# A change to a kernel

A Trainium2 kernel in raw Bass. Each change is traced through the code before it is run; then its result is given, and at the end why.

## The inputs

From the reference program:

~~~python
kernel_name = 'mk_adaln_d2_jaxref_r4_6ee579'
~~~

The reference program's inputs, by name, type and shape:

~~~text
L0_attn_x: float32 [4, 1024, 256]
L0_attn_wq: float32 [256, 256]
L0_attn_wk: float32 [256, 256]
L0_attn_wv: float32 [256, 256]
L0_ffn_w_gate: float32 [704, 256]
L0_ffn_w_up: float32 [704, 256]
L0_ffn_w_down: float32 [256, 704]
L0_c: float32 [4, 256]
L0_wmod: float32 [256, 1536]
L1_attn_W_attn: float32 [512, 256]
L1_attn_alpha: float32 []
L1_attn_beta: float32 []
L1_attn_gamma: float32 []
L1_ffn_ln1_g: float32 [256]
L1_ffn_ln1_b: float32 [256]
L1_ffn_ln2_g: float32 [256]
L1_ffn_ln2_b: float32 [256]
L1_ffn_Wq: float32 [256, 256]
L1_ffn_bq: float32 [256]
L1_ffn_Wk: float32 [256, 256]
L1_ffn_bk: float32 [256]
L1_ffn_Wv: float32 [256, 256]
L1_ffn_bv: float32 [256]
L1_ffn_Wp: float32 [256, 256]
L1_ffn_bp: float32 [256]
L1_ffn_gate_W: float32 [256, 8]
L1_ffn_gate_b: float32 [8]
L1_ffn_exp_W1: float32 [8, 256, 1024]
L1_ffn_exp_b1: float32 [8, 1024]
L1_ffn_exp_W2: float32 [8, 1024, 256]
L1_ffn_exp_b2: float32 [8, 256]
L1_c: float32 [4, 256]
L1_wmod: float32 [256, 1536]
~~~

## The kernel

This version passes the check below. Parts that the changes do not touch are left out, as marked.

~~~python
from collections import namedtuple
from contextlib import ExitStack
import concourse.bass as bass
from concourse import mybir
F32 = mybir.dt.float32
BF16 = mybir.dt.bfloat16
I32 = mybir.dt.int32
U32 = mybir.dt.uint32
ALU = mybir.AluOpType
ACT = mybir.ActivationFunctionType
AX = mybir.AxisListType
P = 128
B, T, D = 4, 1024, 256
TT = T // P
KC = D // P
BANK = 512
# ... lines 17 to 24 left out
NHEAD, HD = 16, 16
HG = 4
# ... lines 27 to 39 left out
NSTACK = 2
# ... lines 41 to 54 left out
NE, HID = 8, 1024
HC = HID // P
NTT = B * TT
TILES = 2 * NTT + NE - 1
EARLY = 16
REG = B * T + P
DUMMY = NE * REG
MW = 5
Job = namedtuple("Job", "eng name args cost lag after kind banks frees")
def job(eng, name, *args, cost, after=(), lag=0.15, kind="", banks="", frees=None):
    return Job(eng, name, args, cost, lag, after, kind, banks, frees)
def turned_jobs(name, n, after, cost=0.62):
    jobs = []
# ... lines 68 to 72 left out
    jobs = [job("act", "cs", cost=0.3, kind="silu", after=[("wmod_in", 0)])]
# ... lines 74 to 91 left out
    jobs = [job("sp", "x_in", n, cost=3.7, lag=3.0 if n else 2.2, after=[("mod_store",)] * (n == 0) + [("sums_out", n - 1, 3), ("alpha", n - 1, 3)] * (n > 0) + [("base_out", n - 3)] * (n > 2)
                + [("values", 2 * GROUPS * (n - 2) + GROUPS - 1)] * (n > 1))]
    for half in range(2):
        jobs.append(job("dve", "stats1", n, half, cost=1.5 + 0.7 * half, after=[("x_in", n) if n else ("x0_in",)]))
    jobs.append(job("pool", "root_l", n, 0, cost=2.9, after=[("stats1", n, 1)]))
    for half in range(2):
# ... lines 98 to 124 left out
    jobs = [job("pool", "root_l", n, 1, cost=2.2, after=[("gated0", n, TT - 1)])]
# ... lines 126 to 133 left out
def ffn_jobs(n):
    jobs = []
    for s in range(TT + 3):
        t = s
        if t < TT:
# ... lines 139 to 145 left out
            jobs.append(job("pool", "hidden_d", n, t, cost=3.3, after=[("hidden_b", n, t)] + [("turn_h", n, t - 2, 1)] * (t > 1)))
        t = s - 2
        if 0 <= t < TT:
            for k in range(2):
                jobs.append(job("pe", "turn_h", n, t, k, cost=0.46 - 0.22 * k, after=[("hidden_d", n, t)], kind="f32", banks="side"))
                jobs.append(job("act", "turn_h_out", n, t, k, cost=0.62, after=[("turn_h", n, t, k)]
                                + [("down", n, t - 2)] * (t > 1), frees=("turn_h", n, t, k)))
            jobs.append(job("pe", "down", n, t, cost=2.6, after=[("turn_h_out", n, t, 1)] + [("wturn_out", 2, 1)] * (n == 0 and t == 0), kind="f32", banks="side"))
            jobs.append(job("dve", "ffn_out", n, t, cost=1.6 + 0.7 * (t == TT - 1), after=[("down", n, t)], frees=("down", n, t)))
    return jobs
def split_jobs(i, name, after):
    n, jobs = i // 2, []
    for u in range(8):
        jobs.append(job("pe", name, n, u, cost=1.72, after=after(u % 2), kind="f32", banks="side"))
# ... lines 160 to 164 left out
        jobs.append(job("sp", "split_out", i, u, cost=1.4, lag=3.0, after=[("split_c", i, u)]))
    return jobs
# ... lines 167 to 173 stand in the diff
    for f in range(4):
        jobs.append(job("pe", "sums", n, f, cost=1.6, after=[("prefix", n), ("qk1", n, 7)], kind="f32", banks="side"))
        jobs.append(job("dve", "sums_out", n, f, cost=1.15, after=[("sums", n, f)] + [("sums_add", n, f - 2)] * (f > 1),
                        frees=("sums", n, f)))
        jobs.append(job("pool", "alpha", n, f, cost=2.9, after=[("lng", n, 3)]))
        jobs.append(job("pool", "sums_add", n, f, cost=1.45, after=[("sums_out", n, f)]))
    return jobs
def middle_jobs(b):
    last = GROUPS * 2 * b + GROUPS - 1
    jobs = [job("dve", "stats3", b, half, cost=1.5 + 0.7 * half, after=[("norm_add", last, half), ("sums_add", b, 3), ("alpha", b, 3)]
                + [("ln5", b - 1, 3)] * (b > 0)) for half in range(2)]
    jobs.append(job("pool", "root_c", b, 0, cost=2.2, after=[("stats3", b, 1)]))
    for i in range(4):
        jobs.append(job("dve", "ln3", b, i, cost=2.6 + 0.7 * (i == 3), after=[("root_c", b, 0), ("modc_in", b), ("values", last)]))
    jobs.append(job("pool", "root_c", b, 1, cost=2.9, after=[("ln3", b, 3)]))
    for i in range(2):
        jobs.append(job("act", "ln4", b, i, cost=1.75, after=[("root_c", b, 1)] + [("turny_out", b - 1, 3), ("base", b - 1, 3), ("route", b - 1)] * (b > 0) + [("early_tiles",)] * (b == B - 1)))
    jobs += turned_jobs("turnc", b, lambda half: [("ln4", b, half)], 0.83)
    jobs += split_jobs(2 * b + 1, "qk2", lambda half: [("turnc_out", b, 2 * half + 1)])
    for f in range(4):
        jobs.append(job("pe", "vc", b, f, cost=1.75, after=[("turnc_out", b, 3)], kind="f32", banks="side"))
        jobs.append(job("act", "vc_out", b, f, cost=0.65, after=[("vc", b, f)], frees=("vc", b, f)))
    return jobs
def last_jobs(b):
    end = GROUPS * (2 * b + 1) + GROUPS - 1
    jobs = [job("pool", "add_h", b, q, cost=1.45, after=[("ln4", b, 1)]) for q in range(4)]
    jobs += turned_jobs("turny", b, lambda half: [("norm", end, half)] + [("v0", b + 2, 3)] * (b + 2 < B)
                        + [("qk1", b + 1, 7)] * (b + 2 == B), 0.83)
    for f in range(4):
        jobs.append(job("pe", "proj", b, f, cost=1.75, after=[("turny_out", b, 2 * (f // 2) + 1)], kind="f32", banks="side"))
        jobs.append(job("dve", "proj_out", b, f, cost=1.75 + 0.7 * (f == 3), after=[("proj", b, f), ("add_h", b, 3)],
                        frees=("proj", b, f)))
        jobs.append(job("pool", "base", b, f, cost=2.9, after=[("proj_out", b, f)]))
    jobs.append(job("sp", "base_out", b, cost=0.1, lag=5.0, after=[("base", b, 3)]))
    if b + 1 < B:
        jobs.append(job("sp", "modc_in", b + 1, cost=0.1, lag=5.0, after=[("base", b, 3)]))
# ... lines 210 to 215 stand in the diff
    jobs.append(job("pe", "count", b, cost=0.6, after=[("top2", b)], kind="f32", banks="side"))
# ... lines 217 to 242 stand in the diff
        jobs.append(job("dve", "wcopy", j, cost=0.4, after=[("consts_in",), ("early_tiles",)] + [("gelu", j - 2, 1)] * (j > 1)))
    def up(j):
        for k in range(2):
            jobs.append(job("pe", "up", j, k, cost=1.9, after=[("xcopy", j), ("w1_in", j)], kind="f32", banks="side"))
            jobs.append(job("act", "gelu", j, k, cost=1.55, kind="gelu", after=[("up", j, k), ("wcopy", j)] + [("dn", j - 2)] * (j > 1), frees=("up", j, k)))
    def down(j):
        jobs.append(job("pe", "dn", j, cost=3.6, after=[("gelu", j, 1)], kind="f32", banks="side"))
# ... lines 250 to 256 stand in the diff
        weights(j)
    up(0)
    gain(0)
    for j in range(EARLY):
        if j + 2 < EARLY:
            get(j + 2)
            turn(j + 2)
            weights(j + 2)
        if j + 1 < EARLY:
            up(j + 1)
        down(j)
        if j + 1 < EARLY:
            gain(j + 1)
    return jobs
def maxima_jobs(gg):
    i, g = divmod(gg, GROUPS)
    ready = [("split_out", i, u) for u in range(4 * (g // 2) + 4)]
    if gg >= NSTACK:
        ready.append(("score", gg - NSTACK, NSTEP - 1, HG - 1))
    if i % 2 and g == 1:
        ready.append(("vc", i // 2, 3))
    jobs = [job("sp", "stack", gg, cost=1.9, lag=4.6, after=ready)]
    for half in range(CHUNKS):
# ... lines 280 to 292 left out
    jobs = []
# ... lines 294 to 311 left out
    jobs = [job("pool", "values", gg, cost=2.4, after=values)]
    for n, (qc, kt) in enumerate(STEPS):
        off = max(0, kt * P - qc * BANK)
        after = [("exp", gg, n, HG - 1), ("values", gg)]
# ... lines 316 to 329 left out
SPARE = {"wide": (6, 7), "score": (), "max": (6, 7), "side": (0, 1, 2, 3, 4), "pair": (0, 1, 2, 3)}
# ... lines 331 to 335 left out
def urgency(lanes):
    after, jobs = {}, []
    for lane, each in enumerate(lanes):
# ... lines 339 to 348 left out
    before = {}
# ... lines 350 to 353 left out
    cost = {key: WEIGHTS[lane] * j.cost for key, j, lane in jobs}
    lag = {key: j.lag for key, j, _ in jobs}
# ... lines 356 to 369 left out
class Flow:
# ... lines 371 to 373 left out
        self.at = [{eng: 0 for eng in ENGINES} for _ in lanes]
# ... lines 375 to 377 left out
        self.kind = {"pe": "f32", "act": "exp"}
        self.bank, self.full, self.free, self.before = {}, {}, {}, {}
# ... lines 380 to 385 left out
        jobs, at = self.lanes[lane][eng], self.at[lane][eng]
        return jobs[at] if at < len(jobs) else None
    def banks_for(self, j, now):
# ... lines 389 to 391 left out
        spare = [bank for bank in SPARE[j.banks] if self.may_lend(bank, j)]
# ... lines 393 to 416 left out
        at = self.free_at[j.eng]
# ... lines 418 to 430 left out
        at = self.earliest(j)
        key = (j.name, *j.args)
        cost = j.cost
# ... lines 434 to 489 left out
    lanes.append(sum((middle_jobs(b) for b in range(B)), []))
    lanes.append(sum((attention0_jobs(n) + rounding_jobs(n) + ffn_jobs(n) + tokens_jobs(n) for n in range(B)), []))
    lanes.append(sum((last_jobs(b) for b in range(B)), []))
# ... lines 493 to 496 left out
def build(nc, A, out):
    ctx = ExitStack()
    with ctx:
        def sb(name, shape, dt=F32):
            return ctx.enter_context(nc.sbuf_tensor(name, shape, dt))
        def sem(name):
            return ctx.enter_context(nc.semaphore(name))
# ... lines 504 to 520 left out
        zero = sb("zero", [P, HG * HD])
# ... lines 522 to 529 left out
        yT = sb("yT", [P, BANK])
# ... lines 531 to 535 left out
        tokf = sb("tokf", [P, TT])
        reg0 = sb("reg0", [P, NE])
        run_n = sb("run_n", [P, NE])
        used = sb("used", [P, NE])
        te_i = sb("te_i", [P, TILES], I32)
        row_i = sb("row_i", [P, TILES], I32)
# ... lines 542 to 566 left out
        def over(name, shape, at, dt=F32):
# ... lines 568 to 604 left out
        def rest_of(i, u):
            if u % QF < 2:
                return split_in[i % 2][0][:, u % QF]
            return yT[:] if i % 2 else split1_r[:]
        hTc = nc.alloc_sbuf_tensor_at("hTc", [P, KC, T], F32, offset=qs_at[1])
# ... lines 610 to 612 left out
        def later(name, shape, dt=F32, at=None):
            size = 2 if dt == BF16 else 4
            for n in shape[1:]:
                size *= n
            where = place[0] if at is None else at
            if at is None:
                place[0] += (size + 31) // 32 * 32
            return nc.alloc_sbuf_tensor_at(name, shape, dt, offset=where)
        W2s = later("W2s", [P, NE, HC, D])
        w1c = later("w1c", [P, 2, KC, HID])
        xg = later("xg", [P, 2, D])
        xgT = later("xgT", [P, 2, D])
# ... lines 625 to 631 stand in the diff
        b2s = later("b2s", [P, NE, D])
        assert place[0] <= qs_at[1]
        def scratch(at, *shape):
            size = 1
            for n in shape:
                size *= n
            part = v[:].rearrange("p t d -> p (t d)")[:, at:at + size]
            if len(shape) == 2:
                part = part.rearrange("p (a b) -> p a b", b=shape[1])
            return part
        hot1, hot2, hot, tot, scan_a, scan_b = (scratch(TT * NE * k, TT, NE) for k in range(6))
        which = scratch(384, TT, 2)
        slot_f = scratch(400, 2, TT)
# ... lines 645 to 652 stand in the diff
        cmp_u = scratch(640 + NE * NTT + (TILES - EARLY) * NE, TILES - EARLY, NE)
        iota_l = scratch(640 + NE * NTT + 2 * (TILES - EARLY) * NE, TILES - EARLY)
        fill = yT[:, 0:32 * MW].rearrange("p (a k) -> p a k", k=MW)
        ps = ctx.enter_context(nc.psum_tensor("ps", [P, 8, BANK], F32))
# ... lines 657 to 674 left out
        quant_t, quant_c = er_flat[:, 0:WG * D], er_flat[:, WG * D:2 * WG * D]
        mod_rows = er[:].rearrange("p a n -> p (a n)")[:, 0:(2 * MODS + 2) * D].rearrange("p (m d) -> p m d", d=D)
# ... lines 677 to 684 stand in the diff
        s_wld = [sem(f"ffn_weight{m}_in") for m in range(3)]
        s_wq = sem("ffn_weight_quantised")
        s_ct = sem("c_in")
        s_wm = [sem(f"wmod{k}_in") for k in range(3)]
# ... lines 689 to 711 left out
        s_stack = [[sem(f"stack{n}_half{k}_in") for k in range(CHUNKS)] for n in range(NSTACK)]
# ... lines 713 to 715 left out
        s_min = [sem(f"maximum{k}_in") for k in range(CHUNKS)]
# ... lines 717 to 731 left out
        s_flat = sem("rows_made")
        s_bout = sem("base_stored")
        s_braw = sem("expert_bias_in")
        s_fill = sem("rows_filled")
# ... lines 736 to 739 left out
        s_route = sem("route_made")
        s_wdiff = sem("logits_subtracted")
# ... lines 742 to 748 stand in the diff
        s_w1c = sem("expert_w1_copied")
        s_y2, s_yo = sem("expert_out_summed"), sem("expert_out_scaled")
# ... lines 751 to 753 left out
        FILLS = NE + 3
# ... lines 755 to 762 left out
        def filled(eng, *key):
            eng.wait_ge(s_full, ORDER.full[key])
            return ORDER.bank[key]
# ... lines 766 to 774 left out
        LATE = TILES - EARLY
# ... lines 776 to 787 left out
        def _(sp):
# ... lines 789 to 851 left out
            def split_out(i, u):
# ... lines 853 to 855 left out
                for at, first, n in ((0, 0, NPART), (NPART, 1 - k, 2), (NPART + 2, part_at(k, 0), 1)):
                    sp.dma_start(dst[:, at:at + n], parts[:, first:first + n]).then_inc(s_pout[i % 2][u % 4], 16)
            def stack(gg):
                i, g = divmod(gg, GROUPS)
                w, slot = HG * HD, gg % NSTACK
# ... lines 861 to 866 left out
                for half in range(CHUNKS):
                    for k, dst in ((0, qs[slot]), (1, ks[slot])):
                        sp.dma_start(dst[0:STACK, half],
                                     parts_d[i % 2, k, half, g * w:(g + 1) * w].rearrange("(g d) n t -> (d n) g t", d=HD))\
                          .then_inc(s_stack[slot][half], 16)
# ... lines 872 to 876 left out
            def base_out(b):
                sp.wait_ge(s_base, 4 * b + 4)
                if b == 0:
                    sp.wait_ge(s_fill, 16 * FILLS)
                sp.dma_start(acc_d[b * T:(b + 1) * T].rearrange("(t p) d -> p t d", p=P), x[b % 3][:]).then_inc(s_bout, 16)
            def w2_in(e):
                if e == 0:
                    filled(sp, "vc", B - 1, 3)
# ... lines 885 to 891 stand in the diff
                sp.dma_start(b2s[:].rearrange("p e d -> p (e d)"),
                             A["b2"].rearrange("e d -> (e d)").partition_broadcast(P)).then_inc(s_const2, 16)
                sp.dma_start(gb4[:], mod_d[:, (MODS + GB) * D:(MODS + GB + 1) * D].partition_broadcast(P))\
                  .then_inc(s_const2, 16)
            def at(table, j, top):
                return sp.value_load(table[0:1, bass.ds(j, 1)] if not isinstance(j, int) else table[0:1, j:j + 1],
                                     min_val=0, max_val=top)
            def w1_load(e, k):
                sp.dma_start(w1c[:, k], A["W1"][bass.ds(e, 1)].rearrange("o (c p) n -> p (o c) n", p=P)).then_inc(s_w1[k], 16)
            def w1_in(j):
                if j >= 2:
# ... lines 903 to 944 stand in the diff
                e = at(te_i, i + EARLY, NE - 1)
                if n >= 2:
                    sp.wait_ge(s_mid, i * 2 - 2)
                w1_load(e, n % 2)
            def sp_step(i, half, n):
                if not isinstance(i, int) or i + 1 < LATE:
                    x_next(i + 1, n + 1)
                w1_next(i, n)
            x_next(0, 0)
            steps(sp, sp_step)
            sp.wait_ge(s_put, 16 * TILES)
            sp.dma_start(out.rearrange("b (q t) d -> (b q) (t d)", q=P // B),
                         acc_d[0:B * T].rearrange("(p t) d -> p (t d)", p=P)).then_inc(s_fin, 16)
            sp.wait_ge(s_fin, 16)
        @block.gpsimd
        def _(pool):
# ... lines 961 to 968 left out
            pool.memset(zero[:], 0.0)
            pool.memset(downto[:], 1.0)
            pool.memset(vg[:], 0.0)
            pool.iota(cg[:], [[P, TT]], base=1, channel_multiplier=1, allow_small_or_imprecise_dtypes=True)
            pool.drain()
            for m in (ident, identb):
                pool.affine_select(out=m[:], in_=m[:], compare_op=ALU.not_equal, fill=1.0, base=0,
                                   pattern=[[-1, P]], channel_multiplier=1)
            pool.affine_select(out=upto[:], in_=upto[:], compare_op=ALU.is_ge, fill=0.0, base=0,
                               pattern=[[1, P]], channel_multiplier=-1)
            pool.affine_select(out=downto[:], in_=downto[:], compare_op=ALU.is_ge, fill=0.0, base=0,
                               pattern=[[-1, P]], channel_multiplier=1)
            for g in range(2):
                pool.memset(vg[:, g, :, :, HD:HD + 1], 1.0)
            pool.affine_select(out=mask_q[:], in_=mask_q[:], compare_op=ALU.is_ge, fill=NEG, base=0,
                               pattern=[[-1, P]], channel_multiplier=1)
            pool.affine_select(out=mask_k[:], in_=mask_k[:], compare_op=ALU.is_ge, fill=NEG, base=0,
                               pattern=[[1, P]], channel_multiplier=-1)
            pool.drain().then_inc(s_const, 1)
            pool.memset(fill, 0.0)
            pool.iota(iota_e[:], [[1, NE]], base=0, channel_multiplier=0, allow_small_or_imprecise_dtypes=True)
            pool.iota(iota_n[:], [[P, NTT]], base=0, channel_multiplier=0, allow_small_or_imprecise_dtypes=True)
            pool.iota(tokf[:], [[P, TT]], base=0, channel_multiplier=1, allow_small_or_imprecise_dtypes=True)
            pool.iota(reg0[:], [[REG, NE]], base=-1, channel_multiplier=0, allow_small_or_imprecise_dtypes=True)
# ... lines 993 to 999 stand in the diff
            pool.drain().then_inc(s_one, 1)
            def root(lane, count, shifted):
# ... lines 1002 to 1006 left out
                if shifted:
                    pool.tensor_tensor(shift[:, lane], mv[:, lane, :, 0], rstd[:, lane], ALU.mult)
                    pool.drain()
                    pool.tensor_tensor(shift[:, lane], zero[:, 0:TT], shift[:, lane], ALU.subtract)
                    pool.drain()
                pool.sem_inc(s_rstd[lane], 1)
            def root_l(n, k):
                root(0, 3 * n + k, k == 0)
            def root_c(b, k):
                root(1, 3 * b + k, k == 1)
            def gate_v(n, f):
# ... lines 1018 to 1021 left out
                pool.tensor_tensor(pair, pair, mod_a[:, GA0].unsqueeze(1).broadcast_to([P, 2, D]), ALU.mult).then_inc(s_gv, 1)
            def mask0(n, j):
# ... lines 1024 to 1026 left out
            def round_d(n, half):
# ... lines 1028 to 1036 left out
            def hidden_d(n, t):
# ... lines 1038 to 1097 left out
            def add_h(b, q):
# ... lines 1099 to 1101 left out
                pool.tensor_tensor(ht, ht, rows[:, 2].unsqueeze(1).broadcast_to([P, 2, D]), ALU.add)
                pool.drain().then_inc(s_addh, 1)
            def base(b, f):
                pool.wait_ge(s_proj, 4 * b + f + 1)
                xt, y = x[b % 3][:, 2 * f:2 * f + 2], v[:, 2 * f:2 * f + 2]
                pool.tensor_tensor(y, h[b % 2][:, 2 * f:2 * f + 2], mod_c[:, GB1].unsqueeze(1).broadcast_to([P, 2, D]), ALU.mult)
# ... lines 1108 to 1110 left out
            def send(b, t):
                if t == 0:
                    pool.wait_ge(s_route, b + 1)
                    if b == 0:
# ... lines 1115 to 1129 stand in the diff
            def put(j):
                pool.wait_ge(s_yo, j + 1)
                if j:
                    pool.wait_ge(s_put, 16 * j)
# ... lines 1134 to 1140 stand in the diff
            batches_end(pool)
            def put_late(i, n):
# ... lines 1143 to 1149 stand in the diff
            def silu_c():
                act.wait_ge(s_ct, 16 * 5)
# ... lines 1152 to 1172 left out
            def ln4(b, half):
                if half == 0:
# ... lines 1175 to 1178 left out
                    if b == B - 1:
                        act.wait_ge(s_tab, 1)
# ... lines 1181 to 1269 left out
            def products_copy(gg, qc):
                if gg == 0 and qc == 0:
                    act.wait_ge(s_fill, 16 * FILLS)
                act.wait_ge(s_av, PIECES * gg + HG * (max(n for n in range(NSTEP) if STEPS[n][0] == qc) + 1))
                if gg or qc:
                    filled(act, "turn_p", gg - (qc == 0), (qc - 1) % CHUNKS)
                act.copy(yT[:], ps[:, YB]).then_inc(s_yT, 1)
# ... lines 1277 to 1303 left out
            def x_copy(i, half, n):
                act.wait_ge(s_tx, i + 1)
                act.copy(xgT[:, n % 2], ps[:, 4 + n % 2, 0:D]).then_inc(s_xTc, 1)
            def gelu(i, n):
                k = n % 2
                act.wait_ge(s_w1c, i + (EARLY + 1))
# ... lines 1310 to 1325 left out
        def _(dve):
# ... lines 1327 to 1473 left out
                if t == TT - 1:
                    moments(0)
# ... lines 1476 to 1482 stand in the diff
                dve.wait_ge(s_split[i % 2], 8 * (i // 2) + u + 1)
                r = rest_of(i, u)
# ... lines 1485 to 1523 left out
            def ln5(b, i):
# ... lines 1525 to 1527 left out
                dve.drain().then_inc(s_flat, 1)
            def top2(b):
                bank = filled(dve, "gate", b)
                dve.tensor_tensor(lg, ps[:, bank, 0:TT * NE].rearrange("p (t e) -> p t e", e=NE),
                                  gate_b[:].unsqueeze(1).broadcast_to([P, TT, NE]), ALU.add).then_inc(s_read["dve"], 1)
# ... lines 1533 to 1549 left out
            def route(b):
# ... lines 1551 to 1562 left out
                incl, spare = a_, b_
                full = [P, TT, NE]
                dve.tensor_tensor(spare, incl, tot, ALU.subtract)
                dve.drain()
                dve.tensor_tensor(spare, spare, seen, ALU.add).then_inc(s_read["dve"], 1)
                dve.drain()
                dve.tensor_tensor(spare, spare, run_n[:].unsqueeze(1).broadcast_to(full), ALU.add)
                dve.drain()
                for one in (hot1, hot2):
                    dve.tensor_tensor(one, one, spare, ALU.mult)
                dve.tensor_tensor(run_n[:], run_n[:], incl[:, TT - 1], ALU.add)
                dve.wait_ge(s_chance, b + 1)
                dve.tensor_scalar(wt[:, 1], wdiff, 1.0, None, ALU.add)
                dve.tensor_scalar(toki, tokf[:], float(b * T), None, ALU.add)
                dve.drain()
                for n, one in enumerate((hot1, hot2)):
                    dve.tensor_reduce(slot_f[:, n], one, AX.X, ALU.add)
                dve.reciprocal(wt[:, 0], wt[:, 1])
# ... lines 1581 to 1587 stand in the diff
                    dve.tensor_copy(mt[:, :, n, b], wt[:, n])
                    if b:
                        dve.tensor_scalar(mt[:, :, n, b - 1], wt[:, n], 0.0, None, ALU.mult)
                    dve.tensor_copy(mt[:, :, n, MW - 1].bitcast(I32), toki)
                dve.drain().then_inc(s_route, 1)
            def running(a_):
                b_ = cum_a
                d = 1
                while d < NE:
# ... lines 1597 to 1599 left out
                    a_, b_ = b_, (cum_b if b_ is cum_a else cum_a)
                    d *= 2
                return a_
            def counted(below):
                dve.tensor_tensor(count_n, run_n[:], reg0[:], ALU.subtract)
                dve.drain()
                if below:
                    dve.tensor_scalar(count_n, count_n, -float(below), None, ALU.add)
# ... lines 1608 to 1613 left out
            def table(cum, at, n, start, numbers):
# ... lines 1615 to 1633 left out
                dve.tensor_scalar(row_i[:, at:at + n], row_f[:, 0:n], float(start), None, ALU.add)
                dve.drain().then_inc(s_tab, 1)
            def early_tiles():
                counted(P - 1)
                cum = running(ntile)
                dve.tensor_scalar(cum, cum, float(EARLY), None, ALU.min)
# ... lines 1640 to 1643 left out
                dve.tensor_tensor(first, cum, used[:], ALU.subtract)
                dve.tensor_scalar(place_of, reg0[:], 1.0, None, ALU.add)
                dve.drain()
                dve.scalar_tensor_tensor(out=place_of, in0=first, scalar=-float(P), in1=place_of, op0=ALU.mult, op1=ALU.add)
                dve.drain()
                table(cum, 0, EARLY, 0, iota_n[:, 0:EARLY])
            def late_tiles():
                dve.tensor_copy(iota_l[:, 0:NTT], iota_n[:])
# ... lines 1652 to 1660 stand in the diff
                dve.drain()
                dve.scalar_tensor_tensor(out=place_of, in0=first, scalar=-float(P), in1=place_of, op0=ALU.mult, op1=ALU.add)
                dve.drain()
                dve.scalar_tensor_tensor(out=place_of, in0=used[:], scalar=float(P), in1=place_of, op0=ALU.mult, op1=ALU.add)
                dve.drain()
                table(cum, EARLY, LATE, DUMMY, iota_l)
            def expert(j):
                return dve.value_load(te_i[0:1, bass.ds(j, 1)] if not isinstance(j, int) else te_i[0:1, j:j + 1],
                                      min_val=0, max_val=NE - 1)
            def w_copy(e, k):
                return dve.tensor_copy(b1c[:, k], b1_col[:, bass.ds(e, 1)].rearrange("p o c -> p (o c)"))
            def shares(k, slot):
                dve.tensor_scalar(share[:, k], gb4[:, 0], mt_in[:, slot, 0:1], None, ALU.mult)
                for b in range(1, B):
                    dve.drain()
                    dve.scalar_tensor_tensor(out=share[:, k], in0=gb4[:, b], scalar=mt_in[:, slot, b:b + 1], in1=share[:, k],
                                             op0=ALU.mult, op1=ALU.add)
                dve.drain()
            def y_scaled(e, k, bank, sign):
                dve.tensor_tensor(yo[:, k], ps[:, bank, 0:D], b2s[:, bass.ds(e, 1)].rearrange("p o d -> p (o d)"),
# ... lines 1681 to 1683 left out
            def wcopy(j):
                if j == 0:
                    dve.wait_ge(s_tab, 1)
                    dve.wait_ge(s_const2, 32)
                if j >= 2:
# ... lines 1689 to 1695 stand in the diff
                    dve.wait_ge(s_put, 16 * (j - 1))
                y_scaled(expert(j), j % 2, filled(dve, "dn", j), s_read["dve"])
            def max_out(gg, half, which):
# ... lines 1699 to 1702 left out
                else:
                    row = ps[:, bank] if w * n <= BANK else bank2(bank)
                    part = row[:, 0:w * n].rearrange("p (g n) -> p g n", n=w)
                units = mcol[:, gg % 2, half].rearrange("p (g t) -> p g t", g=HG)[:, heads[0]:heads[-1] + 1, qt % 4]
# ... lines 1707 to 1721 left out
            def normalise(gg, qc):
# ... lines 1723 to 1732 left out
                for t in range(4):
                    mm = dve.tensor_tensor(out_of[:, t].rearrange("p (g d) -> p g d", d=HD), prod[:, t, :, 0:HD],
                                           rinv4[:, t].unsqueeze(2).broadcast_to([P, HG, HD]), ALU.mult)
# ... lines 1736 to 1741 left out
            dve_jobs = {"wquant": wquant, "mod_out": mod_out, "mods": mods, "bturn_out": bturn_out, "route": route, "early_tiles": early_tiles, "late_tiles": late_tiles, "wcopy": wcopy, "gain": gain,
                        "yout": yout, "stats1": stats1, "max0": max0, "gated0": gated0, "ln2": ln2, "round_a": round_a,
                        "round_c": round_c_, "hidden_a": hidden_a, "hidden_b": hidden_b, "ffn_out": ffn_out, "lng": lng,
                        "split_d": split_d, "sums_out": sums_out, "stats3": stats3, "ln3": ln3,
                        "proj_out": proj_out, "ln5": ln5, "top2": top2,
# ... lines 1747 to 1749 left out
            def w_next(i, n):
                e = expert(i + EARLY)
                if n >= 2:
# ... lines 1753 to 1759 stand in the diff
                dve.wait_ge(s_y2, i + 1)
                if n >= 2:
                    dve.wait_ge(s_put, i * 16 + 16 * (EARLY - 1))
                y_scaled(e, n % 2, 6 + n % 2, s_seen)
            def dve_step(i, half, n):
                if not isinstance(i, int) or i + 2 < LATE:
                    w_next(i + 2, n + 2)
                y_next(i, n)
                if not isinstance(i, int) or i + 1 < LATE:
# ... lines 1769 to 1774 left out
        def _(pe):
# ... lines 1776 to 1830 left out
            def turnf(b, f):
                pe.wait_ge(s_flat, 4 * b + 2 * (f // 2) + 2)
# ... lines 1833 to 1875 left out
            def gate_or_up(m, name):
                def fill(n, t):
# ... lines 1878 to 1917 left out
            def qk2(b, u):
# ... lines 1919 to 1921 left out
            def vc(b, f):
# ... lines 1923 to 1935 left out
            def max_unit(gg, half, which):
                slot = gg % NSTACK
                qt, heads = MAX_FILLS[half][which]
                if which == 0:
                    pe.wait_ge(s_stack[slot][half], (gg // NSTACK + 1) * STACK_IN)
                bank, w = empty("max", gg, half, which), (qt + 1) * P
                for at, hh in enumerate(heads):
                    to = at * BANK if len(heads) == 2 else at * w
# ... lines 1944 to 1962 left out
            def score_piece(gg, n, hh):
                qc, kt = STEPS[n]
                off = max(0, kt * P - qc * BANK)
                slot = gg % NSTACK
# ... lines 1967 to 1978 left out
            def product_step(gg, n):
# ... lines 1980 to 1987 left out
                for hh in range(HG):
                    pe.matmul(ps[32 * hh:32 * hh + 32, YB, off:], vg[:, gg % 2, kt, hh],
                              er[:, (n * HG + hh) % ER, off:], start=(kt == 0), stop=(kt == final)).then_inc(s_av, 1)
# ... lines 1991 to 1999 left out
            def tile_turn(k, bank):
                for c in range(KC):
                    mm = pe.transpose(ps[:, bank, c * P:(c + 1) * P], xg[:, k, c * P:(c + 1) * P], ident[:])
# ... lines 2003 to 2008 left out
            def tile_down(j, k, bank):
                e = expert(j)
                w = W2s[:, bass.ds(e, 1)].rearrange("p o c n -> p (o c) n")
                for c in range(HC):
# ... lines 2013 to 2019 stand in the diff
                pe.wait_ge(s_w1[j % 2], 16 * (j // 2 + 1))
                bank = empty("up", j, half)
# ... lines 2022 to 2029 left out
            pe_jobs = {"modp": modp, "wturn": wturn, "bturn": bturn, "count": count, "xturn": xturn, "up": up_half, "dn": dn, "turn1": turn1, "turn2": turn2, "turng": turng, "turnc": turnc, "turny": turny, "turnf": turnf,
                       "qk0": qk0, "v0": v0_, "score0": score0, "turn_e": turn_e, "mix0": mix0,
                       "ffn_gate": gate_or_up(0, "ffn_gate"), "ffn_up": gate_or_up(1, "ffn_up"), "turn_h": turn_h,
                       "down": down, "qk1": qk1, "sums": sums, "qk2": qk2, "vc": vc, "proj": proj, "gate": gate,
                       "max": max_unit, "turn_m": turn_maxima, "turn_p": turn_products, "score": score_piece,
                       "product": product_step}
# ... lines 2036 to 2042 stand in the diff
            def up(i, half, n):
                k = n % 2
                pe.wait_ge(s_xTc, i + 1)
                pe.wait_ge(s_w1[k], half * 16 + 16 * (EARLY // 2 + 1))
# ... lines 2047 to 2052 left out
            def down(i, n):
# ... lines 2054 to 2056 left out
                tile_down(i + EARLY, n % 2, 6 + n % 2).then_inc(s_y2, 1)
            def pe_step(i, half, n):
                if not isinstance(i, int) or i + 2 < LATE:
                    turn_x(i + 2, half + 1, n + 2)
                if not isinstance(i, int) or i + 1 < LATE:
# ... lines 2062 to 2094 left out
~~~

## The check

Each version is built for the chip and then run in the instruction-level simulator with its race detector on. The run must end, and the outputs must be finite and agree with the reference within bounds. A version can fail by a data race, a semaphore race, a deadlock, NaN or inf, wrong values, a read of memory that it has not written, or a refusal by the build. The simulator fills memory that was never written with NaN and refuses most reads of bytes that still belong to an earlier tile.

## Change 1, to the kernel above

~~~diff
--- before.py
+++ after.py
@@ -167,7 +167,7 @@
 def tokens_jobs(n):
     jobs = [job("pool", "root_l", n, 2, cost=2.2, after=[("ffn_out", n, TT - 1)])]
     for i in range(4):
-        jobs.append(job("dve", "lng", n, i, cost=2.0, after=[("root_l", n, 2)] + [("send", n - 2, TT - 1)] * (n > 1)))
+        jobs.append(job("dve", "lng", n, i, cost=2.0, after=[("root_l", n, 2)] + [("rows_out", n - 2)] * (n > 1)))
     jobs += turned_jobs("turng", n, lambda half: [("lng", n, 2 * half + 1)])
     jobs.append(job("pool", "prefix", n, cost=7.0, after=[("lng", n, 3)]))
     jobs += split_jobs(2 * n, "qk1", lambda half: [("turng_out", n, 2 * half + 1)])
@@ -210,6 +210,7 @@
     jobs.append(job("pool", "root_c", b, 2, cost=2.2, after=[("proj_out", b, 3)]))
     for i in range(4):
         jobs.append(job("dve", "ln5", b, i, cost=2.0, after=[("root_c", b, 2), ("base", b, i)]))
+    jobs.append(job("sp", "rows_out", b, cost=0.8, lag=7.0, after=[("ln5", b, 3)]))
     jobs += turned_jobs("turnf", b, lambda half: [("ln5", b, 2 * half + 1)])
     jobs.append(job("pe", "gate", b, cost=1.0, after=[("turnf_out", b, 3)], kind="f32", banks="side"))
     jobs.append(job("dve", "top2", b, cost=4.6, after=[("gate", b)] + [("send", b - 1, TT - 1)] * (b > 0), frees=("gate", b)))
@@ -217,26 +218,25 @@
     jobs.append(job("act", "chance", b, cost=0.25, kind="exp", after=[("top2", b)]))
     jobs.append(job("dve", "route", b, cost=4.5, after=[("count", b), ("chance", b)], frees=("count", b)))
     for t in range(TT):
-        jobs.append(job("pool", "send", b, t, cost=5.2, lag=2.5, after=[("route", b)]))
+        jobs.append(job("pool", "send", b, t, cost=2.6, lag=2.5, after=[("route", b)]))
     if b == B - 2:
         jobs.append(job("dve", "early_tiles", cost=3.5, after=[("route", b)]))
     if b == B - 1:
         jobs.append(job("dve", "late_tiles", cost=5.0, after=[("route", b)]))
-        for e in range(NE):
-            jobs.append(job("pool", "pad", e, cost=1.1, lag=2.5, after=[("late_tiles",)]))
     return jobs
 def tile_jobs():
     last = 2 * B * GROUPS - 1
     jobs = []
     for e in range(NE):
         jobs.append(job("sp", "w2_in", e, cost=0.1, lag=6.0, after=[("w2_in", e - 1)] if e else
-                        [("vc", B - 1, 3), ("qk2", B - 1, 7), ("ln4", B - 1, 1), ("send", B - 2, TT - 1), ("base_out", B - 2)]))
+                        [("vc", B - 1, 3), ("qk2", B - 1, 7), ("ln4", B - 1, 1), ("rows_out", B - 2), ("base_out", B - 2)]))
     jobs.append(job("sp", "consts_in", cost=0.2, lag=5.0, after=[("w2_in", NE - 1), ("score", last - 1, NSTEP - 1, HG - 1)]))
     def get(j):
-        after = [("consts_in",), ("early_tiles",)] + [("xturn", j - 2)] * (j > 1) + [("put", j - 8)] * (j > 7)
-        jobs.append(job("sp", "x_get", j, cost=0.2, lag=2.4, after=after))
+        after = [("consts_in",), ("early_tiles",), ("send", B - 2, TT - 1)] + [("put", j - 8)] * (j > 7)
+        jobs.append(job("sp", "rec_in", j, cost=0.2, lag=2.4, after=after))
+        jobs.append(job("pool", "fetch", j, cost=1.3, lag=3.0, after=[("rec_in", j), ("rows_out", B - 2)] + [("xturn", j - 2)] * (j > 1)))
     def turn(j):
-        jobs.append(job("pe", "xturn", j, cost=0.45, after=[("x_get", j)], kind="f32", banks="side"))
+        jobs.append(job("pe", "xturn", j, cost=0.45, after=[("fetch", j)], kind="f32", banks="side"))
         jobs.append(job("act", "xcopy", j, cost=0.4, after=[("xturn", j)] + [("up", j - 2, 1)] * (j > 1), frees=("xturn", j)))
     def weights(j):
         jobs.append(job("sp", "w1_in", j, cost=0.2, lag=6.5, after=[("consts_in",), ("early_tiles",)] + [("up", j - 2, 1)] * (j > 1)))
@@ -250,7 +250,7 @@
         jobs.append(job("dve", "yout", j, cost=1.0, after=[("dn", j), ("gain", j)] + [("put", j - 2)] * (j > 1), frees=("dn", j)))
         jobs.append(job("pool", "put", j, cost=1.1, lag=2.5, after=[("yout", j)] + [("put", j - 1)] * (j > 0)))
     def gain(j):
-        jobs.append(job("dve", "gain", j, cost=2.1, after=[("x_get", j), ("consts_in",)] + [("yout", j - 2)] * (j > 1)))
+        jobs.append(job("dve", "gain", j, cost=2.1, after=[("rec_in", j), ("consts_in",)] + [("yout", j - 2)] * (j > 1)))
     for j in range(2):
         get(j)
         turn(j)
@@ -625,7 +625,6 @@
         midT = later("midT", [P, 2, HC, P])
         yo = later("yo", [P, 2, D])
         share = later("share", [P, 2, D])
-        zrow = later("zrow", [P, D])
         b1c = later("b1c", [P, 2, HC])
         mt_in = later("mt_in", [P, 8, MW])
         gb4 = later("gb4", [P, B, D])
@@ -645,8 +644,7 @@
         wt = scratch(416, 2, TT)
         wdiff = scratch(432, TT)
         toki = scratch(440, TT)
-        count_n, ntile, cum_a, cum_b, first, place_of, zidx = (scratch(448 + NE * k, NE) for k in range(7))
-        pad_i = scratch(504, NE).bitcast(I32)
+        count_n, ntile, cum_a, cum_b, first, place_of = (scratch(448 + NE * k, NE) for k in range(6))
         te_f, row_f = (scratch(512 + (TILES - EARLY) * k, TILES - EARLY) for k in range(2))
         cmp_n = scratch(640, NE, NTT)
         cmp_t = scratch(640 + NE * NTT, TILES - EARLY, NE)
@@ -677,8 +675,8 @@
         mod = mod_rows[:, 0:2 * MODS].rearrange("p (l m) d -> p l m d", l=2)
         mod_d = nc.dram_tensor("mod_d", [B, (2 * MODS + 2) * D], F32).ap()
         parts_d = nc.dram_tensor("parts_d", [2, 2, CHUNKS, D, ROWS6, BANK], BF16).ap()
-        acc_d = nc.dram_tensor("acc_d", [2 * B * T, D], F32).ap()
-        xs_d = nc.dram_tensor("xs_d", [DUMMY + P, D], F32).ap()
+        acc_d = nc.dram_tensor("acc_d", [B * T + P, D], F32).ap()
+        rows_d = nc.dram_tensor("rows_d", [B * T + P, D], F32).ap()
         mt_d = nc.dram_tensor("mt_d", [DUMMY + P, MW], F32).ap()
         s_w = sem("weights_in")
         s_const = sem("constants_made")
@@ -742,7 +740,8 @@
         s_chance = sem("logits_exponent")
         s_tab = sem("tile_table_made")
         s_sent = [sem(f"rows{b}_sent") for b in range(B)]
-        s_pad = sem("rows_padded")
+        s_rows = sem("rows_stored")
+        s_rec = [sem("record0_in"), sem("record1_in")]
         s_xg = [sem("x0_in"), sem("x1_in")]
         s_tx, s_xTc = sem("x_turned"), sem("x_copied")
         s_mid, s_gelu = sem("mid_summed"), sem("gelu_done")
@@ -885,7 +884,7 @@
                     filled(sp, "qk2", B - 1, 7)
                     sp.wait_ge(s_t2, 2 * B)
                     sp.wait_ge(s_bout, 16 * (B - 1))
-                    sp.wait_ge(s_sent[B - 2], 64 * TT)
+                    sp.wait_ge(s_rows, 16 * (B - 1))
                 sp.dma_start(W2s[:, e], A["W2"][e].rearrange("(c p) n -> p c n", p=P)).then_inc(s_w2in, 16)
             def consts_in():
                 filled(sp, "score", 2 * B * GROUPS - 2, NSTEP - 1, HG - 1)
@@ -903,42 +902,40 @@
                     filled(sp, "up", j - 2, 1)
                 w1_load(at(te_i, j, NE - 1), j % 2)
             def tile_in(row, k, slot):
-                sp.dma_start(xg[:, k], xs_d[bass.ds(row, P)]).then_inc(s_xg[k], 16)
-                sp.dma_start(mt_in[:, slot], mt_d[bass.ds(row, P)]).then_inc(s_xg[k], 16)
-            def x_get(j):
+                sp.dma_start(mt_in[:, slot], mt_d[bass.ds(row, P)]).then_inc(s_rec[k], 16)
+            def rec_in(j):
                 if j == 0:
                     sp.wait_ge(s_tab, 1)
                     for b in range(B - 1):
-                        sp.wait_ge(s_sent[b], 64 * TT)
-                if j >= 2:
-                    filled(sp, "xturn", j - 2)
+                        sp.wait_ge(s_sent[b], 32 * TT)
                 if j >= 8:
                     sp.wait_ge(s_put, 16 * (j - 7))
                 tile_in(at(row_i, j, DUMMY), j % 2, j % 8)
+            def rows_out(b):
+                sp.wait_ge(s_flat, 4 * b + 4)
+                sp.dma_start(rows_d[b * T:(b + 1) * T].rearrange("(t p) d -> p t d", p=P), h[b % 2][:]).then_inc(s_rows, 16)
             def fills():
                 sp.wait_ge(s_const, 1)
                 sp.wait_ge(s_marks, 1)
                 for e in range(NE):
                     sp.dma_start(mt_d[e * REG:e * REG + B * T].rearrange("(p a) k -> p (a k)", p=P),
                                  yT[:, 0:32 * MW]).then_inc(s_fill, 16)
-                sp.dma_start(mt_d[DUMMY:DUMMY + P], yT[:, 0:MW]).then_inc(s_fill, 16)
+                sp.dma_start(mt_d[DUMMY:DUMMY + P].rearrange("(p a) k -> p (a k)", a=32), yT[0:P // 32, 0:32 * MW]).then_inc(s_fill, 16)
                 zeros = D // (HG * HD)
-                sp.dma_start(xs_d[DUMMY:DUMMY + P].rearrange("p (a d) -> p a d", d=HG * HD),
-                             zero[:].unsqueeze(1).broadcast_to([P, zeros, HG * HD])).then_inc(s_fill, 16)
-                sp.dma_start(acc_d[B * T:2 * B * T].rearrange("(p s) d -> p (s d)", p=P).rearrange("p (a d) -> p a d", d=HG * HD),
-                             zero[:].unsqueeze(1).broadcast_to([P, B * T // P * zeros, HG * HD])).then_inc(s_fill, 16)
+                for spare in (rows_d, acc_d):
+                    sp.dma_start(spare[B * T:B * T + P].rearrange("p (a d) -> p a d", d=HG * HD),
+                                 zero[:].unsqueeze(1).broadcast_to([P, zeros, HG * HD])).then_inc(s_fill, 16)
             sp_jobs = {"mod_store": mod_store, "fills": fills, "x_in": x_in, "modc_in": modc_in, "split_out": split_out, "base_out": base_out,
                        "stack": stack, "maxima": maxima, "w1_in": w1_in, "consts_in": consts_in,
-                       "w2_in": w2_in, "x_get": x_get}
+                       "w2_in": w2_in, "rec_in": rec_in, "rows_out": rows_out}
             run("sp", sp_jobs)
             sp.wait_ge(s_bout, 16 * B)
-            sp.wait_ge(s_sent[B - 1], 64 * TT)
-            sp.wait_ge(s_pad, 16 * NE)
+            sp.wait_ge(s_sent[B - 1], 32 * TT)
+            sp.wait_ge(s_rows, 16 * B)
+            sp.wait_ge(s_tab, 2)
             batches_end(sp)
             def x_next(i, n):
                 row = at(row_i, i + EARLY, DUMMY)
-                if n >= 2:
-                    sp.wait_ge(s_tx, i - 1)
                 sp.wait_ge(s_put, i * 16 + 16 * (EARLY - 7))
                 tile_in(row, n % 2, n % 8)
             def w1_next(i, n):
@@ -993,7 +990,9 @@
             pool.iota(run_n[:], [[REG, NE]], base=-1, channel_multiplier=0, allow_small_or_imprecise_dtypes=True)
             pool.memset(mt[:], 0.0)
             pool.drain()
-            pool.iota(fill[:, :, MW - 1].bitcast(I32), [[1, 32]], base=B * T, channel_multiplier=32)
+            pool.iota(fill[:, :, MW - 1].bitcast(I32), [[1, 32]], base=0, channel_multiplier=32)
+            pool.drain()
+            pool.tensor_scalar(fill[:, :, MW - 1].bitcast(I32), fill[:, :, MW - 1].bitcast(I32), P - 1, B * T, ALU.bitwise_and, ALU.bitwise_or)
             pool.drain().then_inc(s_marks, 1)
             for k in ks:
                 pool.memset(k[STACK:STACK + NPART], 1.0)
@@ -1115,15 +1114,17 @@
                         pool.wait_ge(s_fill, 16 * FILLS)
                 for n in range(2):
                     to = bass.IndirectOffsetOnAxis(ap=slot_i[:, n, t:t + 1], axis=0)
-                    pool.indirect_dma_start(xs_d, to, h[b % 2][:, t], None).then_inc(s_sent[b], 16)
                     pool.indirect_dma_start(mt_d, to, mt[:, t, n], None).then_inc(s_sent[b], 16)
-            def pad(e):
-                if e == 0:
-                    pool.wait_ge(s_tab, 2)
-                    pool.memset(zrow[:], 0.0)
-                    pool.drain()
-                pool.indirect_dma_start(xs_d, bass.IndirectOffsetOnAxis(ap=pad_i[:, e:e + 1], axis=0), zrow[:], None)\
-                    .then_inc(s_pad, 16)
+            def fetch_x(k, slot):
+                pool.indirect_dma_start(xg[:, k], None, rows_d,
+                                        bass.IndirectOffsetOnAxis(ap=mt_in[:, slot, MW - 1:MW].bitcast(I32), axis=0)).then_inc(s_xg[k], 16)
+            def fetch(j):
+                if j == 0:
+                    pool.wait_ge(s_rows, 16 * (B - 1))
+                if j >= 2:
+                    filled(pool, "xturn", j - 2)
+                pool.wait_ge(s_rec[j % 2], 16 * (j // 2 + 1))
+                fetch_x(j % 2, j % 8)
             def add_out(k, slot):
                 pool.indirect_dma_start(acc_d, bass.IndirectOffsetOnAxis(ap=mt_in[:, slot, MW - 1:MW].bitcast(I32), axis=0),
                                         yo[:, k], None, compute_op=ALU.add).then_inc(s_put, 16)
@@ -1134,7 +1135,7 @@
                 else:
                     pool.wait_ge(s_bout, 16 * (B - 1))
                 add_out(j % 2, j % 8)
-            pool_jobs = {"send": send, "pad": pad, "put": put, "root_l": root_l, "root_c": root_c, "mask0": mask0, "round_d": round_d, "hidden_d": hidden_d,
+            pool_jobs = {"send": send, "fetch": fetch, "put": put, "root_l": root_l, "root_c": root_c, "mask0": mask0, "round_d": round_d, "hidden_d": hidden_d,
                          "prefix": prefix, "values": group_values, "gate_v": gate_v, "alpha": alpha, "sums_add": sums_add,
                          "norm_add": norm_add, "split_c": split_c, "add_h": add_h, "base": base}
             run("pool", pool_jobs)
@@ -1143,7 +1144,17 @@
                 pool.wait_ge(s_yo, i + (EARLY + 1))
                 pool.wait_ge(s_put, i * 16 + 16 * EARLY)
                 add_out(n % 2, n % 8)
+            def fetch_late(i):
+                if i >= 2:
+                    pool.wait_ge(s_tx, i - 1)
+                pool.wait_ge(s_rec[i % 2], 16 * ((EARLY + i) // 2 + 1))
+                fetch_x(i % 2, i % 8)
+            pool.wait_ge(s_rows, 16 * B)
+            for i in range(2):
+                fetch_late(i)
             for i in range(LATE):
+                if i + 2 < LATE:
+                    fetch_late(i + 2)
                 put_late(i, i)
         @block.scalar
         def _(act):
@@ -1476,7 +1487,7 @@
             def lng(n, i):
                 dve.wait_ge(s_rstd[0], 3 * n + 3)
                 if n >= 2 and i == 0:
-                    dve.wait_ge(s_sent[n - 2], 64 * TT)
+                    dve.wait_ge(s_rows, 16 * (n - 1))
                 affine(x[n % 3], h[n % 2], 0, (2 * i, 2 * i + 1), mod_a[:, CA1], mod_a[:, SA1])
                 dve.drain().then_inc(s_hg, 1)
             def split_d(i, u):
@@ -1581,7 +1592,7 @@
                 dve.drain()
                 dve.tensor_tensor(wt[:, 1], wdiff, wt[:, 0], ALU.mult)
                 if b:
-                    dve.wait_ge(s_sent[b - 1], 64 * TT)
+                    dve.wait_ge(s_sent[b - 1], 32 * TT)
                 dve.tensor_copy(slot_i[:], slot_f)
                 dve.drain()
                 for n in range(2):
@@ -1652,9 +1663,7 @@
                 dve.tensor_scalar(iota_l[:, NTT:], iota_n[:, 0:LATE - NTT], float(P * NTT), None, ALU.add)
                 counted(0)
                 dve.tensor_tensor(ntile, ntile, used[:], ALU.subtract)
-                dve.tensor_scalar(zidx, run_n[:], tokf[:, 0:1], 1.0, ALU.add, ALU.add)
-                dve.drain()
-                dve.tensor_copy(pad_i, zidx)
+                dve.drain()
                 cum = running(ntile)
                 dve.tensor_tensor(first, cum, ntile, ALU.subtract)
                 dve.tensor_scalar(place_of, reg0[:], 1.0 - DUMMY, None, ALU.add)
@@ -1689,7 +1698,7 @@
                     read_of(dve, "up", j - 2, 1)
                 w_copy(expert(j), j % 2).then_inc(s_w1c, 1)
             def gain(j):
-                dve.wait_ge(s_xg[j % 2], 32 * (j // 2 + 1))
+                dve.wait_ge(s_rec[j % 2], 16 * (j // 2 + 1))
                 shares(j % 2, j % 8)
             def yout(j):
                 if j >= 2:
@@ -1753,7 +1762,7 @@
                     dve.wait_ge(s_gelu, i - 1)
                 w_copy(e, n % 2).then_inc(s_w1c, 1)
             def gain_next(half, n):
-                dve.wait_ge(s_xg[n % 2], half * 32 + 32 * (EARLY // 2 + 1))
+                dve.wait_ge(s_rec[n % 2], half * 16 + 16 * (EARLY // 2 + 1))
                 shares(n % 2, n % 8)
             def y_next(i, n):
                 e = expert(i + EARLY)
@@ -2013,7 +2022,7 @@
                     mm = pe.matmul(ps[:, bank, 0:D], midT[:, k, c], w[:, c], start=(c == 0), stop=(c == HC - 1))
                 return mm
             def xturn(j):
-                pe.wait_ge(s_xg[j % 2], 32 * (j // 2 + 1))
+                pe.wait_ge(s_xg[j % 2], 16 * (j // 2 + 1))
                 tile_turn(j % 2, empty("xturn", j)).then_inc(s_full, 1)
             def up_half(j, half):
                 read_of(pe, "xturn", j)
@@ -2036,7 +2045,7 @@
             run("pe", pe_jobs)
             batches_end(pe)
             def turn_x(i, half, n):
-                pe.wait_ge(s_xg[n % 2], half * 32 + 32 * (EARLY // 2 + 1))
+                pe.wait_ge(s_xg[n % 2], half * 16 + 16 * (EARLY // 2 + 1))
                 if n >= 2:
                     pe.wait_ge(s_xTc, i - 1)
                 tile_turn(n % 2, 4 + n % 2).then_inc(s_tx, 1)
~~~

### Trace

1. Hunks in order.
- Job lists: `lng` now follows `rows_out`, a new sp job after `ln5`. `send` is halved and the `pad` jobs go. `x_get` splits into `rec_in` (sp) and `fetch` (pool), and `gain` follows `rec_in`.
- SBUF: `zrow`, `zidx`, `pad_i` go.
- DRAM: `acc_d` shrinks to B*T+P rows and `rows_d` replaces `xs_d`.
- Semaphores: `s_pad` goes; `s_rows` and `s_rec[2]` arrive.
- sp: the `w2_in` wait changes, `tile_in` loads only `mt_in`, `rec_in` drops the `xturn` wait, `fills` is rewritten, and `x_next` drops the `s_tx` wait.
- pool: fill marks, `send` (one scatter per n), `fetch_x`, `fetch`, `fetch_late`.
- dve and pe: wait counts on `s_rows`, `s_sent`, `s_rec`, `s_xg`; `late_tiles` shortened.

2. Fill marks. The iota gives 32p+a, 0 to 4095; `bitwise_and` with 127 and `bitwise_or` with 4096 give 4096 to 4223. Drains separate iota, mask and the `s_marks` increment. An aligned window of 128 records holds 128 distinct spare rows, so no padding index repeats in one accumulating DMA. The dummy block takes `yT[0:4, 0:160]` as (4, 32·5): marks 4096 to 4223. Whether Pool accepts 32-bit bitwise tensor_scalar with integer immediates the Trainium skill does not say; some build risk stays open.

3. Fill count. `FILLS = NE + 3` is 11: 8 regions, 1 dummy, 2 spare blocks (`rows_d`, `acc_d`). Both DRAM tensors have 4224 rows, so row 4223 is in bounds. The spare rows of `rows_d` are written before `base_out(0)`, which waits `16 * FILLS`.

4. Does `send` still count right? For each b there are TT·2 = 16 DMAs of 16, so 256 = 32·TT. All printed waits use `32 * TT`; this closes.

5. `s_rows`: can a wait be met by the wrong store? `lng(2)` waits 16. `rows_out(1)` comes after `turny(1)`, which follows `v0(3,3)`. On pe that lies in the same lane after `qk1(2)`, itself after `lng(2)`. So only store 0 can supply the 16. `lng(3)` waits 32, and `turny(2)` follows `qk1(3,7)`, so store 2 is later. `w2_in(0)` waits 48 on sp. Store 3 needs batch 3's last stage, placed later as the job dependencies suggest; the computed order is not printed. These counts show no ambiguity.

6. `h` reuse. `rows_out(b)` waits `s_flat` at 4b+4, after each `ln5` drain. The next writer of that buffer, `lng(b+2)`, waits for the store. The W2 overlay waits `s_rows` 48 in place of the scatter. This closes by `sp.wait_ge(s_rows, 16 * (B - 1))`.

7. `late_tiles`. The subtract into `ntile` is followed by `dve.drain()` and then `running(ntile)`. `zidx` and `pad_i` were used only by the removed `pad`. sp now takes `s_tab` 2 directly before reading the late `row_i`. No fault here.

8. `fetch` and `xg`. `fetch(j)` waits `xturn(j-2)`, so `xg[j%2]` is free and at most one fetch per `s_xg[k]` is unconsumed. One DMA of 16 per tile fits `16 * (j // 2 + 1)`; tile 16 needs 16·9, as `turn_x` has with EARLY//2+1 = 9. `fetch_late(0)` follows `put(15)` in pool's jobs; that waits `s_yo` 16, after every early tile was turned.

9. Can the late pool loop lock? `fetch_late(i+2)` stands before `put_late(i)`. It needs `s_tx` i+1 (turn of late tile i) and the record i+2. That record's `x_next` needs `s_put` of 16·(i+11), fewer than the 16+i puts already issued. No cycle appears.

10. `mt_in` slots: 8 slots; tile j overwrites tile j−8, guarded by `s_put` 16·(j−7). That `put` follows its `gain` and `fetch`. The bytes are safe. The semaphore is a separate matter: there are eight slots but only two `s_rec`.

11. Question: can two record loads be in flight on one `s_rec[k]`? The sp order within the tile lane is `rec_in 0, w1_in 0, rec_in 1, w1_in 1, rec_in 2, w1_in 2, ...`. For `rec_in(2)` the tests `j == 0` and `j >= 8` are both false, so it waits on nothing. `w1_in(0)` and `w1_in(1)` skip their `if j >= 2` wait. Removed was `filled(sp, "xturn", j - 2)`, which had made load 2 wait until tile 0 had been consumed. Now load 0 and load 2 both add 16 to `s_rec[0]`, with nothing in their lane making load 0 land first.

12. Who waits? `fetch(0)` has `pool.wait_ge(s_rec[0], 16)` and `gain(0)` has `dve.wait_ge(s_rec[0], 16)`. Load 2's sixteen increments, or a mixture, can meet both. The Trainium skill's DMA page states that completion is not FIFO per issuing engine and gives this case: a shared semaphore between two in-flight DMAs can pass early. `fetch(0)` could then use `mt_in[:, 0]` before it is filled.

13. Does something else on sp separate them? Another lane's sp job could be interleaved with a wait, but neither the jobs' `after` lists nor the printed bodies order load 2 after load 0's completion. For j = 3, `w1_in(2)` waits `up(0,1)`, which stands after `xturn(1)` on pe, so load 1 has landed. For j = 4, `w1_in(3)` waits `up(1,1)`, after `xturn(2)`. The early gap is thus j = 2 against 0.

14. Late part. sp issues `x_next(0)`, `x_next(1)`, `w1_next(0)`, `x_next(2)`, `w1_next(1)`, `x_next(3)`. `x_next(2)` waits `s_put` 16·11, which says only that tile 10 was put. The first `s_mid` wait is in `w1_next(2)`. The removed `s_tx` wait was what held `x_next(2)` until late tile 0 was turned. Loads 16 and 18 therefore share `s_rec[0]`, and loads 17 and 19 share `s_rec[1]`, while `fetch_late(0)` waits 16·9. The same flaw shows independently of the schedule of jobs.

15. Indirect accesses to `rows_d` while `rows_out(3)` writes: early records name tokens of batches 0 to 2 or spare rows, and `fetch(0)` waits `s_rows` 48, so the rows are disjoint. The late fetches wait 64.

16. Ranking. The shared `s_rec` is met first, at `fetch(0)` and `gain(0)`, and again with the late loads. A read of unfilled `mt_in` or wrong values would only follow from that ambiguous wait. The Pool bitwise operation is a lesser, open risk at build. The forecast is a semaphore race on `s_rec`.

Verdict before the run: it fails with a semaphore race (chance of passing: 14 in 100).

### Result

The version was refused by the build.

~~~text
AssertionError: tensor_scalar on nc.gpsimd: op0=bitwise_and and op1=bitwise_or must each be one of bypass, add, subtract, mult, max, min, is_equal, is_gt, is_ge, is_le, is_lt, the Pool engine's TENSOR_SCALAR op set (neuron-cc: NCC_IXCG966 "Instruction engine check failed (Pool)"; a bit-vector op pair is a Vector-engine-only form there, NCC_IBIR766). not_equal and the bit-vector ops run on nc.vector.tensor_scalar; divide, pow, mod and abs_max on neither engine's tensor_scalar
  line 2102, in kernel: build(nc, aps, out)
  line 956, in build: @block.gpsimd
  line 995, in _: pool.tensor_scalar(fill[:, :, MW - 1].bitcast(I32), fill[:, :, MW - 1].bitcast(I32), P - 1, B * T, ALU.bitwise_and, ALU.bitwise_or)
~~~

## Trying a fix

The message refuses the Pool `tensor_scalar` that change 1 added after the fill `iota`: `bitwise_and` and `bitwise_or` are outside Pool's op set, a risk step 2 left open. No other printed Pool line uses a bit op. With `acc_d` and `rows_d` at `B * T + P` rows, a repair on Pool must give 128 distinct marks, 4096 to 4223, per aligned window without them. `iota` writes 4096 + p on partition p; the fill then stores record 128a + p from partition p, and the dummy block one record per partition. This avoids a handover to the vector engine. Steps 11 to 14 name a second fault that the refusal hid: loads j and j-2 share `s_rec[j % 2]` unordered. The patch makes SP wait for the earlier load, at the move to the late tiles too, and gives `x_next` its `s_tx` wait back.

~~~diff
--- before.py
+++ after.py
@@ -911,4 +911,6 @@
                 if j >= 8:
                     sp.wait_ge(s_put, 16 * (j - 7))
+                if j >= 2:
+                    sp.wait_ge(s_rec[j % 2], 16 * (j // 2))
                 tile_in(at(row_i, j, DUMMY), j % 2, j % 8)
             def rows_out(b):
@@ -919,7 +921,6 @@
                 sp.wait_ge(s_marks, 1)
                 for e in range(NE):
-                    sp.dma_start(mt_d[e * REG:e * REG + B * T].rearrange("(p a) k -> p (a k)", p=P),
-                                 yT[:, 0:32 * MW]).then_inc(s_fill, 16)
-                sp.dma_start(mt_d[DUMMY:DUMMY + P].rearrange("(p a) k -> p (a k)", a=32), yT[0:P // 32, 0:32 * MW]).then_inc(s_fill, 16)
+                    sp.dma_start(mt_d[e * REG:e * REG + B * T].rearrange("(a p) k -> p a k", p=P), fill).then_inc(s_fill, 16)
+                sp.dma_start(mt_d[DUMMY:DUMMY + P], yT[:, 0:MW]).then_inc(s_fill, 16)
                 zeros = D // (HG * HD)
                 for spare in (rows_d, acc_d):
@@ -934,7 +935,11 @@
             sp.wait_ge(s_rows, 16 * B)
             sp.wait_ge(s_tab, 2)
+            for k in range(2):
+                sp.wait_ge(s_rec[k], 8 * EARLY)
             batches_end(sp)
             def x_next(i, n):
                 row = at(row_i, i + EARLY, DUMMY)
+                if n >= 2:
+                    sp.wait_ge(s_tx, i - 1)
                 sp.wait_ge(s_put, i * 16 + 16 * (EARLY - 7))
                 tile_in(row, n % 2, n % 8)
@@ -991,7 +996,5 @@
             pool.memset(mt[:], 0.0)
             pool.drain()
-            pool.iota(fill[:, :, MW - 1].bitcast(I32), [[1, 32]], base=0, channel_multiplier=32)
-            pool.drain()
-            pool.tensor_scalar(fill[:, :, MW - 1].bitcast(I32), fill[:, :, MW - 1].bitcast(I32), P - 1, B * T, ALU.bitwise_and, ALU.bitwise_or)
+            pool.iota(fill[:, :, MW - 1].bitcast(I32), [[0, 32]], base=B * T, channel_multiplier=1)
             pool.drain().then_inc(s_marks, 1)
             for k in ks:
~~~

No bit op remains on Pool, and any aligned 128-record window holds each spare row once. `FILLS` stays 11. Each record load is now issued after the one before it on its semaphore has landed: SP waits for earlier loads only, `8 * EARLY` is eight loads of 16, and late turns precede the loads that wait for them. Risks are a zero `iota` step, the 20-byte fill runs, and a further race among the new gathers and stores that the refusal hid. A pass is somewhat likelier than not. Chance of passing: 66 in 100.

The patched version passed the check.

The pass confirms that the build refusal is gone and that the patched version is clean under the check; it was not run on a chip. The patch cures the refusal. No run tested the `s_rec` waits alone, so the hidden race stays argued, not shown. The statement above that loads j and j-2 are unordered is too wide. Among the early loads the gap is load 2 against load 0, as step 13 finds. From load 3 on, `w1_in(j - 1)` already waits for `up(j - 3, 1)`, which stands after `xturn(j - 2)`, so the added `s_rec` wait repeats an order that held. The restored `s_tx` wait holds the record load of late tile i until late tile i-2 is turned, and the fill gives up long runs for 20-byte ones. Masking on `nc.vector` was another place.

## Why change 1 failed

The rule that decides is the Pool engine's own `tensor_scalar` op set, which the build enforces while it reads the `@block.gpsimd` body, so no simulation began.

Before the change no fold was needed. The `iota` with `base=B * T` and `channel_multiplier=32` gave every record of a region its own mark, 4096 to 8191, and `acc_d` had `2 * B * T` rows to hold them. Shrinking `acc_d` to `B * T + P` rows, and giving `rows_d` the same size, called for marks within 4096 to 4223; the change made them with a mask, and the patch makes them without one.

On a chip. The build refuses this version, so no program exists and nothing reaches a chip.

The trace in hindsight. Step 2 stopped at the deciding line and left open whether Pool accepts the bitwise `tensor_scalar`. Step 16 then ranked it as "a lesser, open risk", though a build refusal comes before any run. The printed line gave the engine, the instruction and both ops, which is all that the rule in the message needs. The arithmetic in step 2 (4096 to 4223, 128 distinct) is right.

Steps 11 to 14 recount correctly: loads 0 and 2 share `s_rec[0]` with nothing printed ordering them, and so do late loads 16 and 18. The predicted semaphore race was not run, because the build stopped first. The patched version orders those loads and changes the fill at once, so its pass neither confirms that race nor rules it out.

To carry over. When a change adds a `tensor_scalar` on `nc.gpsimd`, check both ALU ops against Pool's own op set before tracing semaphores; any op outside that set, bitwise ops among them, is refused at build, ahead of any race.
